# Store scheduling on the sync queue, and filler matmuls for the last image on the tensor engine

A Trainium2 kernel in raw Bass, reviewed for correctness before it was run.

## The reference

~~~python
import numpy as np
import jax
import jax.numpy as jnp
def _softmax(x, axis=-1):
    return jax.nn.softmax(x, axis=axis)
def _gelu(x):
    return jax.nn.gelu(x, approximate=True)
def _silu(x):
    return jax.nn.silu(x)
def _sigmoid(x):
    return jax.nn.sigmoid(x)
def _layernorm(x, axis=-1, eps=1e-5):
    m = jnp.mean(x, axis=axis, keepdims=True)
    v = jnp.var(x, axis=axis, keepdims=True)
    return (x - m) / jnp.sqrt(v + eps)
def _scatter_add(tgt, idx, src, axis=0):
    return tgt.at[idx].add(src)
def _segment_sum(src, seg, n):
    return jax.ops.segment_sum(src, seg, n)
kernel_name = 'mk_conv_seq_d1_conv_nchw256_f40d03'
def setup_inputs(seed: int = 0):
    np.random.seed(seed)
    _w = jnp.asarray
    def _rec_inputs():
        import jax
        import jax.numpy as jnp
        _gk = jax.random.key(seed)
        x = 7.22e-05 + 1 * jax.random.normal(jax.random.fold_in(_gk, 1), (16, 256, 64, 32), jnp.float32)
        return x
    x = _rec_inputs()
    def _L0_conv_setup():
        import jax, jax.numpy as jnp
        import numpy as np
        B, C, H, W = (16, 256, 64, 32)
        HID = C // 8
        NEG = -9000000000000000.0
        def _spatial_adj(h, w):
            ii, jj = np.meshgrid(np.arange(h), np.arange(w), indexing='ij')
            pi, pj = (ii.reshape(-1), jj.reshape(-1))
            di = np.abs(pi[:, None] - pi[None, :])
            dj = np.abs(pj[:, None] - pj[None, :])
            return (di <= 1) & (dj <= 1) & ~((di == 0) & (dj == 0))
        def _channel_adj(c):
            i = np.arange(c)
            return np.abs(i[:, None] - i[None, :]) == 1
        def _bn_relu(y, g, b, m, v):
            inv = g / jnp.sqrt(v + 1e-05)
            return jax.nn.relu(y * inv[:, None, None] + (b - m * inv)[:, None, None])
        key = jax.random.key(seed)
        ks = jax.random.split(key, 12)
        return {'x': jax.random.normal(ks[0], (B, C, H, W), dtype=jnp.float32), 'wa': jax.random.normal(ks[1], (HID, C), dtype=jnp.float32) * 0.05, 'ga': jax.random.uniform(ks[2], (HID,), dtype=jnp.float32) + 0.5, 'ba': jax.random.normal(ks[3], (HID,), dtype=jnp.float32) * 0.1, 'ma': jnp.zeros((HID,), dtype=jnp.float32), 'va': jnp.ones((HID,), dtype=jnp.float32), 'ws': jax.random.normal(ks[4], (HID, C), dtype=jnp.float32) * 0.05, 'gs': jax.random.uniform(ks[5], (HID,), dtype=jnp.float32) + 0.5, 'bs': jax.random.normal(ks[6], (HID,), dtype=jnp.float32) * 0.1, 'ms': jnp.zeros((HID,), dtype=jnp.float32), 'vs': jnp.ones((HID,), dtype=jnp.float32), 'gama': jax.random.uniform(ks[7], (1,), dtype=jnp.float32)}
    _L0_conv_all = _L0_conv_setup()
    _L0_conv_in = {k: v for k, v in _L0_conv_all.items() if k in ('wa', 'ga', 'ba', 'ma', 'va', 'ws', 'gs', 'bs', 'ms', 'vs', 'gama', )}
    del _L0_conv_all
    return {
        "x": x,
        "L0_conv_wa": _L0_conv_in["wa"],
        "L0_conv_ga": _L0_conv_in["ga"],
        "L0_conv_ba": _L0_conv_in["ba"],
        "L0_conv_ma": _L0_conv_in["ma"],
        "L0_conv_va": _L0_conv_in["va"],
        "L0_conv_ws": _L0_conv_in["ws"],
        "L0_conv_gs": _L0_conv_in["gs"],
        "L0_conv_bs": _L0_conv_in["bs"],
        "L0_conv_ms": _L0_conv_in["ms"],
        "L0_conv_vs": _L0_conv_in["vs"],
        "L0_conv_gama": _L0_conv_in["gama"],
    }
def reference(x, L0_conv_wa, L0_conv_ga, L0_conv_ba, L0_conv_ma, L0_conv_va, L0_conv_ws, L0_conv_gs, L0_conv_bs, L0_conv_ms, L0_conv_vs, L0_conv_gama):
    import jax
    import jax.numpy as jnp
    def _L0_conv_ref(x, wa, ga, ba, ma, va, ws, gs, bs, ms, vs, gama):
        import jax, jax.numpy as jnp
        import numpy as np
        B, C, H, W = (16, 256, 64, 32)
        HID = C // 8
        NEG = -9000000000000000.0
        def _spatial_adj(h, w):
            ii, jj = np.meshgrid(np.arange(h), np.arange(w), indexing='ij')
            pi, pj = (ii.reshape(-1), jj.reshape(-1))
            di = np.abs(pi[:, None] - pi[None, :])
            dj = np.abs(pj[:, None] - pj[None, :])
            return (di <= 1) & (dj <= 1) & ~((di == 0) & (dj == 0))
        def _channel_adj(c):
            i = np.arange(c)
            return np.abs(i[:, None] - i[None, :]) == 1
        def _bn_relu(y, g, b, m, v):
            inv = g / jnp.sqrt(v + 1e-05)
            return jax.nn.relu(y * inv[:, None, None] + (b - m * inv)[:, None, None])
        b, c, h, w = x.shape
        n = h * w
        adj = jnp.asarray(_spatial_adj(h, w))
        cadj = jnp.asarray(_channel_adj(c))
        alpha = _bn_relu(jnp.einsum('bchw,oc->bohw', x, wa), ga, ba, ma, va)
        sigma = _bn_relu(jnp.einsum('bchw,oc->bohw', x, ws), gs, bs, ms, vs)
        xf = x.reshape(b, c, n)
        af = alpha.reshape(b, -1, n)
        sf = sigma.reshape(b, -1, n)
        att = jnp.einsum('bkn,bkm->bnm', af, sf)
        att = jax.nn.softmax(jnp.where(adj, att, NEG), axis=2)
        h_s = jnp.einsum('bnm,bcm->bcn', att, xf).reshape(b, c, h, w)
        Gc = jnp.einsum('bcn,bdn->bcd', xf, xf)
        catt = jax.nn.softmax(jnp.where(cadj, Gc, NEG), axis=2)
        h_p = jnp.einsum('bcd,bdn->bcn', catt, xf).reshape(b, c, h, w)
        h_prime = jax.nn.elu(h_s + h_p)
        return (1.0 - gama) * x + gama * h_prime
    def _gn(v, G=32, eps=1e-5):
        B_, C_, H_, W_ = v.shape
        g = v.reshape(B_, G, C_ // G, H_, W_)
        m = jnp.mean(g, axis=(2, 3, 4), keepdims=True)
        s = jnp.var(g, axis=(2, 3, 4), keepdims=True)
        return ((g - m) / jnp.sqrt(s + eps)).reshape(v.shape)
    def _ln_c(v, eps=1e-6):
        m = jnp.mean(v, axis=1, keepdims=True)
        s = jnp.var(v, axis=1, keepdims=True)
        return (v - m) / jnp.sqrt(s + eps)
    def _ln_t(v, eps=1e-5):
        m = jnp.mean(v, axis=-1, keepdims=True)
        s = jnp.var(v, axis=-1, keepdims=True)
        return (v - m) / jnp.sqrt(s + eps)
    def _to_tokens(v):
        B_, C_, H_, W_ = v.shape
        return v.reshape(B_, C_, H_ * W_).transpose(0, 2, 1)
    def _from_tokens(t, like):
        B_, C_, H_, W_ = like.shape
        return t.transpose(0, 2, 1).reshape(B_, C_, H_, W_)
    x = _L0_conv_ref(x, L0_conv_wa, L0_conv_ga, L0_conv_ba, L0_conv_ma, L0_conv_va, L0_conv_ws, L0_conv_gs, L0_conv_bs, L0_conv_ms, L0_conv_vs, L0_conv_gama)
    return x
_drawn_inputs = setup_inputs
def setup_inputs(seed=0):
    import zlib
    import numpy as np
    out = dict(_drawn_inputs(seed))
    spreads = {'L0_conv_ma': (0.0, 0.1),
     'L0_conv_va': (1.0, 0.6),
     'L0_conv_ms': (0.0, 0.3),
     'L0_conv_vs': (1.0, 0.594)}
    factors = {}
    for name, (base, spread) in spreads.items():
        noise = np.random.default_rng([zlib.crc32(name.encode()), seed]).standard_normal(out[name].shape)
        drawn = base * np.exp(spread * noise) if base else spread * noise
        out[name] = jnp.asarray(drawn.astype(out[name].dtype))
    for name, factor in factors.items():
        out[name] = (out[name] * factor).astype(out[name].dtype)
    return out
~~~

## The kernel before

This version passed the check below.

~~~python
from contextlib import ExitStack
import concourse.bass as bass
from concourse import mybir
B, C, H, W = 16, 256, 64, 32
HID = C // 8
P = 128
HALF = C // P
N = H * W
QUARTERS = P // HID
QR = H // QUARTERS
QN = QR * W
WIN = 4 * W
KEYS = WIN // 2
GROUPS = N // WIN
GQ = GROUPS // QUARTERS
STEPS = B * QUARTERS
XBUFS = 3
KEYBUFS = 3
BLENDS = 4
NEG = -9000000000000000.0
TOP = 3.0e38
BLOCK = 64
BAND = BLOCK + 1
SHIFT = 96
SIDES, PAIRS, POWERS = 100, 104, 108
EVEN, ODD = 5 * KEYS, 4 * KEYS
HALVES = N // 2
C_ID, C_DOWN = 0, P
C_BAND = 2 * P
C_END = C_BAND + 3 * BAND
C_MASK = C_END + 4
C_ALL = C_MASK + 3 * WIN
TAIL = STEPS - 2
V_GAMA = 8
def graph_attention(nc, x, x_t, x_near, w_t, vectors, constants, out):
    fp32, bf16 = mybir.dt.float32, mybir.dt.bfloat16
    ALU = mybir.AluOpType
    ACT = mybir.ActivationFunctionType
    AX = mybir.AxisListType
    x_img = x.rearrange("b (p h) r w -> b p h (r w)", h=HALF)
    out_img = out.rearrange("b (p h) r w -> b p h (r w)", h=HALF)
    ctx = ExitStack()
    with ctx:
        def sb(name, shape, dt=fp32):
            return ctx.enter_context(nc.sbuf_tensor(name, shape, dt))
        def bank(name):
            return ctx.enter_context(nc.psum_tensor(name, [P, 512], fp32))
        def sem(name):
            return ctx.enter_context(nc.semaphore(name))
        xs = [sb(f"x{j}", [P, HALF, N + 4 * W]) for j in range(XBUFS)]
        near = [sb(f"near{j}", [P, QUARTERS, HALF, QN]) for j in range(2)]
        upper = [sb(f"upper{j}", [P, GROUPS + 1, C]) for j in range(KEYBUFS)]
        const = sb("const", [P, C_ALL])
        zeros_b = sb("zeros_b", [P, QN], bf16)
        wt = sb("wt", [P, HALF, 2 * HID])
        vec = sb("vec", [P, 9])
        bn = sb("bn", [P, 8, 2])
        mix = sb("mix", [P, 2])
        warm = sb("warm", [P, 1])
        query = [sb(f"query{j}", [P, QN]) for j in range(2)]
        key = [sb(f"key{j}", [P, 3 * KEYS + 2 * EVEN]) for j in range(2)]
        neg_max = [sb(f"neg_max{i}", [P, GQ]) for i in range(2)]
        row_sum = [sb(f"row_sum{i}", [P, GQ]) for i in range(2)]
        row_inv = [sb(f"row_inv{i}", [P, GQ]) for i in range(2)]
        probs = [sb(f"probs{i}", [P, GQ, WIN]) for i in range(2)]
        probs_t = [sb(f"probs_t{i}", [P, GQ * P]) for i in range(2)]
        band = sb("band", [P, 3, BAND])
        gram = sb("gram", [P, 1])
        pair_max = sb("pair_max", [P, 2])
        gram_d = sb("gram_d", [P, 2, 2])
        pair_sum = sb("pair_sum", [P, 2])
        pair_inv = sb("pair_inv", [P, 2])
        catt = sb("catt", [P, 2, 2])
        elu = [sb(f"elu{i}", [P, HALF, QN]) for i in range(2)]
        blend = [sb(f"blend{i}", [P, HALF, QN]) for i in range(BLENDS)]
        tr = bank("tr")
        score = [bank(f"score{i}") for i in range(2)]
        gb = bank("gb")
        pairs = gb[:, PAIRS:PAIRS + 4].rearrange("p (s l) -> p s l", l=2)
        powers = gb[:, POWERS:POWERS + 4].rearrange("p (s l) -> p s l", l=2)
        z = [[bank(f"z{i}{h}") for h in range(HALF)] for i in range(2)]
        def projections(b):
            return (gb, gb, gb) if b else (z[0][0], z[0][1], z[1][0])
        vec_in = sem("vec_in")
        wt_in = sem("wt_in")
        masks_in = sem("masks_in")
        ident_in = sem("ident_in")
        x_in = [[sem(f"x_in{j}{i}") for i in range(2)] for j in range(XBUFS)]
        near_in = [[sem(f"near_in{j}{q}") for q in range(QUARTERS)] for j in range(2)]
        upper_in = [[sem(f"upper_in{j}{i}") for i in range(2)] for j in range(KEYBUFS)]
        stored = [sem(f"stored{i}") for i in range(BLENDS)]
        pads_done = sem("pads_done")
        zeros_done = sem("zeros_done")
        bn_step = sem("bn_step")
        bn_var = sem("bn_var")
        bn_root = sem("bn_root")
        bn_done = sem("bn_done")
        z_open = sem("z_open")
        query_done = sem("query_done")
        query_out = sem("query_out")
        odd_done = sem("odd_done")
        odd_out = sem("odd_out")
        even_done = sem("even_done")
        even_out = sem("even_out")
        score_done = sem("score_done")
        max_done = sem("max_done")
        exp_done = sem("exp_done")
        inv_done = sem("inv_done")
        norm_done = sem("norm_done")
        pt_done = sem("pt_done")
        pt_out = sem("pt_out")
        gram_done = sem("gram_done")
        gram_step = sem("gram_step")
        gram_side = sem("gram_side")
        shift_done = sem("shift_done")
        gram_ready = sem("gram_ready")
        gram_exp = sem("gram_exp")
        catt_done = sem("catt_done")
        product_done = sem("product_done")
        mix_done = sem("mix_done")
        z_half = sem("z_half")
        z_done = sem("z_done")
        ez_done = sem("ez_done")
        elu_done = sem("elu_done")
        gama_done = sem("gama_done")
        keep_done = sem("keep_done")
        blend_done = sem("blend_done")
        tail_done = sem("tail_done")
        block = ctx.enter_context(nc.Block())
        ident = const[:, C_ID:C_ID + P]
        def real(s):
            return 0 <= s < STEPS
        def cols(q):
            return slice(W + q * QN, W + (q + 1) * QN)
        @block.sync
        def _(sp):
            def load_x(b, i):
                if b >= XBUFS:
                    s = (b - XBUFS) * QUARTERS + 2 * i + 1
                    sp.wait_ge(even_done, b - XBUFS + 1)
                    sp.wait_ge(product_done, 2 * s + 2)
                    sp.wait_ge(keep_done, s + 1)
                sp.dma_start(xs[b % XBUFS][:, :, W + i * HALVES:W + (i + 1) * HALVES],
                             x_img[b][:, :, i * HALVES:(i + 1) * HALVES]).then_inc(x_in[b % XBUFS][i], 16)
            def load_near(b, q):
                if b >= 2:
                    sp.wait_ge(mix_done, 2 * ((b - 2) * QUARTERS + q) + 2)
                sp.dma_start(near[b % 2][:, q, :, :], x_near[b, q]).then_inc(near_in[b % 2][q], 16)
            def load_by_key(b, i):
                if b >= KEYBUFS:
                    sp.wait_ge(z_done, (b - KEYBUFS) * QUARTERS + 2 * i + 2)
                part = slice(i * GROUPS // 2, (i + 1) * GROUPS // 2 + i)
                sp.dma_start(upper[b % KEYBUFS][:, part, :], x_t[b][:, part, :]).then_inc(upper_in[b % KEYBUFS][i], 16)
            def store(s):
                b, q = s // QUARTERS, s % QUARTERS
                if s < TAIL:
                    sp.wait_ge(blend_done, s + 1)
                    sp.dma_start(out_img[b, :, :, q * QN:(q + 1) * QN], blend[s % BLENDS][:, :, :])\
                        .then_inc(stored[s % BLENDS], 16)
                else:
                    for h in range(HALF):
                        sp.wait_ge(tail_done, 2 * (s - TAIL) + h + 1)
                        sp.dma_start(out_img[b, :, h, q * QN:(q + 1) * QN], blend[s % BLENDS][:, h, :])\
                            .then_inc(stored[s % BLENDS], 16)
            sp.dma_start(const[:, 0:C_BAND], constants[:, 0:C_BAND]).then_inc(ident_in, 16)
            load_x(0, 0)
            load_x(0, 1)
            load_by_key(0, 0)
            load_by_key(0, 1)
            sp.dma_start(const[:, C_BAND:], constants[:, C_BAND:]).then_inc(masks_in, 16)
            sp.wait_ge(odd_done, 1)
            load_near(0, 0)
            load_x(1, 0)
            load_x(1, 1)
            sp.wait_ge(score_done, 2)
            for q in range(1, QUARTERS):
                load_near(0, q)
            load_by_key(1, 0)
            for t in range(STEPS + 2):
                b, q = t // QUARTERS, t % QUARTERS
                if real(t):
                    sp.wait_ge(score_done, t - t % 2 + 2)
                    if t > 0:
                        sp.wait_ge(pt_done, t)
                if t == 1:
                    load_by_key(1, 1)
                if q % 2 == 1 and b + 2 < B:
                    load_by_key(b + 2, q // 2)
                if q % 2 == 0 and b + 2 < B:
                    load_x(b + 2, q // 2)
                if t > 0 and real(t):
                    sp.wait_ge(z_half, t)
                if b + 1 < B:
                    load_near(b + 1, q)
                if real(t - 2):
                    store(t - 2)
            for i in range(BLENDS):
                sp.wait_ge(stored[i], 16 * (STEPS // BLENDS + (i >= TAIL % BLENDS)))
        @block.gpsimd
        def _(pool):
            def keep_x(s):
                b, q = s // QUARTERS, s % QUARTERS
                if s == 0:
                    pool.wait_ge(bn_var, 1)
                pool.wait_ge(x_in[b % XBUFS][q // 2], 16 * (b // XBUFS + 1))
                if s >= BLENDS:
                    pool.wait_ge(stored[s % BLENDS], 16 * (s // BLENDS))
                nc.gpsimd.tensor_scalar(blend[s % BLENDS][:, :, :], xs[b % XBUFS][:, :, cols(q)], mix[:, 0:1],
                                        0.0 if s < TAIL else mix[:, 1:2],
                                        ALU.mult, ALU.add).then_inc(keep_done, 1)
            def add_elu(s):
                pool.wait_ge(elu_done, 2 * s + 2)
                nc.gpsimd.tensor_scalar(elu[s % 2][:, :, :], elu[s % 2][:, :, :], vec[:, V_GAMA:V_GAMA + 1], mix[:, 1:2],
                                        ALU.mult, ALU.add).then_inc(gama_done, 1)
                pool.wait_ge(keep_done, s + 1)
                pool.wait_ge(gama_done, s + 1)
                nc.gpsimd.tensor_tensor(blend[s % BLENDS][:, :, :], elu[s % 2][:, :, :], blend[s % BLENDS][:, :, :],
                                        ALU.add).then_inc(blend_done, 1)
            for j in range(XBUFS):
                nc.gpsimd.memset(xs[j][:, :, 0:W], 0.0).then_inc(pads_done, 1)
                nc.gpsimd.memset(xs[j][:, :, W + N:N + 2 * W], 0.0).then_inc(pads_done, 1)
            pool.wait_ge(bn_done, 1)
            for t in range(STEPS + 2):
                if real(t - 1):
                    keep_x(t - 1)
                if 0 <= t - 2 < TAIL:
                    add_elu(t - 2)
        @block.scalar
        def _(act):
            def move_query(b):
                act.wait_ge(query_done, b + 1)
                nc.scalar.activation(query[b % 2][:, :], projections(b)[0][:, :], ACT.Relu, bias=bn[:, 7, 0:1],
                                     scale=bn[:, 6, 0:1]).then_inc(query_out, 1)
            def move_odd(b):
                act.wait_ge(odd_done, b + 1)
                nc.scalar.activation(key[b % 2][:, EVEN:EVEN + ODD], projections(b)[1][:, 0:ODD], ACT.Relu,
                                     bias=bn[:, 7, 1:2], scale=bn[:, 6, 1:2]).then_inc(odd_out, 1)
            def move_even(b):
                act.wait_ge(even_done, b + 1)
                nc.scalar.activation(key[b % 2][:, 0:EVEN], projections(b)[2][:, 0:EVEN], ACT.Relu,
                                     bias=bn[:, 7, 1:2], scale=bn[:, 6, 1:2]).then_inc(even_out, 1)
            def exp_scores(s):
                act.wait_ge(max_done, s + 1)
                for v in range(GQ):
                    at = score[s % 2][:, v * WIN:(v + 1) * WIN]
                    last = nc.scalar.activation(at, at, ACT.Exp, bias=neg_max[s % 2][:, v:v + 1], scale=-1.0, accum_out=row_sum[s % 2][:, v:v + 1])
                last.then_inc(exp_done, 1)
            def exp_gram(b):
                act.wait_ge(gram_ready, b + 1)
                nc.scalar.activation(powers, gram_d[:, :, :], ACT.Exp).then_inc(gram_exp, 1)
            def move_probs(s):
                act.wait_ge(pt_done, s + 1)
                if s >= 2:
                    act.wait_ge(z_done, s - 1)
                nc.scalar.activation(probs_t[s % 2][:, :], tr[:, :], ACT.Copy).then_inc(pt_out, 1)
            def weigh_own(s, h):
                b, q = s // QUARTERS, s % QUARTERS
                act.wait_ge(catt_done, b + 1)
                if s < 2:
                    act.wait_ge(z_open, 1)
                if s >= 2:
                    act.wait_ge(elu_done, 2 * (s - 2) + h + 1)
                nc.scalar.activation(z[s % 2][h][:, :], xs[b % XBUFS][:, 1 - h, cols(q)], ACT.Identity,
                                     scale=catt[:, h, 1 - h:2 - h], bias=1.0).then_inc(product_done, 1)
            def exp_z(s, h):
                act.wait_ge(z_done, s + 1)
                if s >= 2:
                    act.wait_ge(blend_done, s - 1)
                nc.scalar.activation(elu[s % 2][:, h, :], z[s % 2][h][:, :], ACT.Exp, bias=-1.0)\
                    .then_inc(ez_done, 1)
            act.dma_start(vec[:, :], vectors).then_inc(vec_in, 16)
            act.dma_start(wt[:, :, :], w_t).then_inc(wt_in, 16)
            act.wait_ge(bn_var, 1)
            nc.scalar.activation(bn[:, 1, :], bn[:, 0, :], ACT.Sqrt).then_inc(bn_root, 1)
            nc.scalar.activation(warm[:, :], bn[:, 0, 0:1], ACT.Exp)
            act.wait_ge(bn_done, 1)
            move_query(0)
            move_odd(0)
            move_even(0)
            for t in range(STEPS + 2):
                b, q = t // QUARTERS, t % QUARTERS
                ahead = b + 1 < B
                if q == 1 and ahead:
                    move_odd(b + 1)
                if q == 3 and ahead:
                    move_even(b + 1)
                if q == 2 and real(t - 1):
                    move_probs(t - 1)
                for h in range(HALF):
                    if real(t - 2):
                        exp_z(t - 2, h)
                if q != 2 and real(t - 1):
                    move_probs(t - 1)
                if q == 0 and b < B:
                    exp_gram(b)
                if real(t):
                    exp_scores(t)
                for h in range(HALF):
                    if real(t):
                        weigh_own(t, h)
                if q == 1 and ahead:
                    move_query(b + 1)
        @block.vector
        def _(dve):
            steps = [0]
            def chain(ins):
                steps[0] += 1
                ins.then_inc(bn_step, 1)
                dve.wait_ge(bn_step, steps[0])
            gram_steps = [0]
            def then(ins):
                gram_steps[0] += 1
                ins.then_inc(gram_step, 1)
                dve.wait_ge(gram_step, gram_steps[0])
            def maxima(s):
                dve.wait_ge(score_done, s + 1)
                q = s % QUARTERS
                for v in range(GQ):
                    kind = 0 if q == 0 and v == 0 else 2 if q == QUARTERS - 1 and v == GQ - 1 else 1
                    mask = const[:, C_MASK + kind * WIN:C_MASK + (kind + 1) * WIN]
                    at = score[s % 2][:, v * WIN:(v + 1) * WIN]
                    last = nc.vector.tensor_tensor_reduce(at, at, mask, -1.0, TOP, ALU.add, ALU.min, neg_max[s % 2][:, v:v + 1])
                last.then_inc(max_done, 1)
            def normalise(s):
                dve.wait_ge(exp_done, s + 1)
                nc.vector.reciprocal(row_inv[s % 2][:, :], row_sum[s % 2][:, :]).then_inc(inv_done, 1)
                dve.wait_ge(inv_done, s + 1)
                if s >= 2:
                    dve.wait_ge(pt_done, s - 1)
                nc.vector.tensor_tensor(probs[s % 2][:, :, :], score[s % 2][:, :].rearrange("p (v m) -> p v m", m=WIN),
                                        row_inv[s % 2][:, :].unsqueeze(2).to_broadcast([P, GQ, WIN]),
                                        ALU.mult).then_inc(norm_done, 1)
            def mix_channels(s, h):
                b, q = s // QUARTERS, s % QUARTERS
                dve.wait_ge(near_in[b % 2][q], 16 * (b // 2 + 1))
                dve.wait_ge(product_done, 2 * s + h + 1)
                zh = z[s % 2][h]
                nc.vector.scalar_tensor_tensor(zh[:, :], near[b % 2][:, q, h, :], catt[:, h, h:h + 1],
                                               zh[:, :], ALU.mult, ALU.add).then_inc(mix_done, 1)
            def elu_out(s, h):
                dve.wait_ge(ez_done, 2 * s + h + 1)
                to = elu[s % 2][:, h, :] if s < TAIL else z[s % 2][h][:, :]
                nc.vector.scalar_tensor_tensor(to, elu[s % 2][:, h, :], 1.0, z[s % 2][h][:, :],
                                               ALU.min, ALU.max).then_inc(elu_done, 1)
            def add_tail(s, h):
                dve.wait_ge(elu_done, 2 * s + h + 1)
                dve.wait_ge(keep_done, s + 1)
                nc.vector.scalar_tensor_tensor(blend[s % BLENDS][:, h, :], z[s % 2][h][:, :], vec[:, V_GAMA:V_GAMA + 1],
                                               blend[s % BLENDS][:, h, :], ALU.mult, ALU.add).then_inc(tail_done, 1)
            def gram_pick(b):
                dve.wait_ge(gram_done, b + 1)
                then(nc.vector.tensor_tensor(band[:, :, :], const[:, C_BAND:C_BAND + 3 * BAND]
                                             .rearrange("p (l k) -> p l k", l=3),
                                             gb[:, 0:BAND].unsqueeze(1).to_broadcast([P, 3, BAND]),
                                             ALU.mult))
                then(nc.vector.reduce_sum(gb[:, SIDES:SIDES + 3], band[:, :, :], AX.X))
                nc.vector.tensor_copy(gram[:, :], gb[:, SIDES:SIDES + 1]).then_inc(gram_side, 1)
            def gram_softmax_in(b):
                dve.wait_ge(shift_done, b + 1)
                nc.vector.tensor_tensor(gb[:, PAIRS:PAIRS + 3], gb[:, SIDES:SIDES + 3], const[:, C_END:C_END + 3], ALU.add)
                then(nc.vector.tensor_tensor(gb[:, PAIRS + 3:PAIRS + 4], gb[:, SHIFT:SHIFT + 1],
                                             const[:, C_END + 3:C_END + 4], ALU.add))
                then(nc.vector.reduce_max(pair_max[:, :], pairs, AX.X))
                nc.vector.tensor_tensor(gram_d[:, :, :], pairs,
                                        pair_max[:, :].unsqueeze(2).to_broadcast([P, 2, 2]),
                                        ALU.subtract).then_inc(gram_ready, 1)
            def gram_softmax_out(b):
                dve.wait_ge(gram_exp, b + 1)
                then(nc.vector.reduce_sum(pair_sum[:, :], powers, AX.X))
                then(nc.vector.reciprocal(pair_inv[:, :], pair_sum[:, :]))
                nc.vector.tensor_tensor(catt[:, :, :], powers,
                                        pair_inv[:, :].unsqueeze(2).to_broadcast([P, 2, 2]),
                                        ALU.mult).then_inc(catt_done, 1)
            nc.vector.memset(zeros_b[:, :], 0.0).then_inc(zeros_done, 1)
            dve.wait_ge(vec_in, 16)
            part = vec[:, 0:8].rearrange("p (s n) -> p n s", s=2)
            chain(nc.vector.tensor_scalar(bn[:, 0, :], part[:, 3, :], 1e-5, None, ALU.add))
            nc.vector.tensor_scalar(mix[:, 0:1], vec[:, 8:9], -1.0, 1.0, ALU.mult, ALU.add)
            nc.vector.tensor_scalar(mix[:, 1:2], vec[:, 8:9], -1.0, None, ALU.mult).then_inc(bn_var, 1)
            dve.wait_ge(bn_root, 1)
            chain(nc.vector.reciprocal(bn[:, 2, :], bn[:, 1, :]))
            chain(nc.vector.tensor_tensor(bn[:, 3, :], bn[:, 0, :], bn[:, 2, :], ALU.mult))
            chain(nc.vector.tensor_tensor(bn[:, 4, :], bn[:, 1, :], bn[:, 3, :], ALU.add))
            chain(nc.vector.tensor_scalar(bn[:, 3, :], bn[:, 4, :], 0.5, None, ALU.mult))
            chain(nc.vector.reciprocal(bn[:, 5, :], bn[:, 3, :]))
            chain(nc.vector.tensor_tensor(bn[:, 6, :], part[:, 0, :], bn[:, 5, :], ALU.mult))
            chain(nc.vector.tensor_tensor(bn[:, 2, :], part[:, 2, :], bn[:, 6, :], ALU.mult))
            nc.vector.tensor_tensor(bn[:, 7, :], part[:, 1, :], bn[:, 2, :], ALU.subtract).then_inc(bn_done, 1)
            dve.wait_ge(masks_in, 16)
            gram_pick(0)
            for t in range(STEPS + 2):
                b, q = t // QUARTERS, t % QUARTERS
                ahead = b + 1 < B
                if q > 0 and real(t):
                    maxima(t)
                for h in range(HALF):
                    if real(t - 2):
                        elu_out(t - 2, h)
                    if TAIL <= t - 2 < STEPS:
                        add_tail(t - 2, h)
                    if q == 0 and h == 0 and b < B:
                        gram_softmax_in(b)
                        maxima(t)
                        gram_softmax_out(b)
                if q == 3 and ahead:
                    gram_pick(b + 1)
                if real(t):
                    normalise(t)
                for h in range(HALF):
                    if real(t):
                        mix_channels(t, h)
        @block.tensor
        def _(pe):
            def mm(o, l, r, start, stop, **kw):
                return nc.tensor.matmul(o, l, r, start=start, stop=stop, skip_group_check=True, **kw)
            def project_query(b):
                xb = xs[b % XBUFS]
                if b > 0:
                    pe.wait_ge(odd_out, b + 1)
                for h in range(HALF):
                    for q in range(QUARTERS):
                        last = mm(projections(b)[0][q * HID:(q + 1) * HID, :], wt[:, h, 0:HID], xb[:, h, cols(q)],
                                  h == 0, h == HALF - 1, tile_position=(0, q * HID))
                last.then_inc(query_done, 1)
            def project_odd(b):
                xb, pj = xs[b % XBUFS], projections(b)[1]
                for i in range(2):
                    pe.wait_ge(x_in[b % XBUFS][i], 16 * (b // XBUFS + 1))
                if b > 0:
                    pe.wait_ge(catt_done, b)
                for h in range(HALF):
                    for q in range(QUARTERS):
                        odd = xb[:, h, q * QN + 2 * W:(q + 1) * QN + 2 * W].rearrange("p (v m) -> p v m", m=WIN)[:, :, 0:KEYS]
                        last = mm(pj[q * HID:(q + 1) * HID, 0:ODD], wt[:, h, HID:], odd,
                                  h == 0, h == HALF - 1, tile_position=(0, q * HID))
                last.then_inc(odd_done, 1)
            def project_even(b):
                xb = xs[b % XBUFS]
                if b > 0:
                    pe.wait_ge(query_out, b + 1)
                for h in range(HALF):
                    for q in range(QUARTERS):
                        even = xb[:, h, q * QN:(q + 1) * QN + WIN].rearrange("p (v m) -> p v m", m=WIN)[:, :, 0:KEYS]
                        last = mm(projections(b)[2][q * HID:(q + 1) * HID, 0:EVEN], wt[:, h, HID:], even,
                                  h == 0, h == HALF - 1, tile_position=(0, q * HID))
                last.then_inc(even_done, 1)
            def gram_band(b):
                if b > 0:
                    pe.wait_ge(even_out, b + 1)
                for i in range(2):
                    pe.wait_ge(upper_in[b % KEYBUFS][i], 16 * (b // KEYBUFS + 1))
                for g in range(GROUPS + 1):
                    keys = upper[b % KEYBUFS][0:P if g < GROUPS else KEYS, g, :]
                    for blk in range(P // BLOCK):
                        mine, other = blk * BLOCK, P + blk * BLOCK - 1
                        last = mm(gb[mine:mine + BLOCK, 0:BAND], keys[:, mine:mine + BLOCK], keys[:, other:other + BAND],
                                  g == 0, g == GROUPS, tile_position=(0, mine))
                last.then_inc(gram_done, 1)
            def shift_gram(b):
                pe.wait_ge(gram_side, b + 1)
                mm(gb[:, SHIFT:SHIFT + 1], const[:, C_DOWN:C_DOWN + P], gram[:, 0:1], True, True)\
                    .then_inc(shift_done, 1)
            def scores(s):
                b, q = s // QUARTERS, s % QUARTERS
                pe.wait_ge(even_out, b + 1)
                if s > 0:
                    pe.wait_ge(norm_done, s)
                for v in range(GQ):
                    for c in range(2):
                        e0, step = (v + c) * KEYS, EVEN - c * KEYS
                        for i in range(2):
                            rows = slice((q + i) * HID, (q + i + 1) * HID)
                            keys = key[b % 2][rows, e0:e0 + 2 * step].rearrange("p (s m) -> p s m", m=step)[:, :, 0:KEYS]
                            last = mm(score[i][c * KEYS:(c + 1) * KEYS, v * WIN:(v + 1) * WIN],
                                      query[b % 2][rows, v * WIN + c * KEYS:v * WIN + (c + 1) * KEYS], keys,
                                      True, True, tile_position=((q + i) * HID, c * KEYS))
                last.then_inc(score_done, 2)
            def transpose_probs(s):
                pe.wait_ge(norm_done, s + 1)
                if s > 0:
                    pe.wait_ge(pt_out, s)
                for v in range(GQ):
                    last = nc.tensor.transpose(tr[:, v * P:(v + 1) * P], probs[s % 2][:, v, :], ident)
                last.then_inc(pt_done, 1)
            def z_sums(s, phase):
                b, q = s // QUARTERS, s % QUARTERS
                if phase == 0:
                    pe.wait_ge(pt_out, s + 1)
                    pe.wait_ge(mix_done, 2 * s + 2)
                else:
                    pe.wait_ge(z_half, s + 1)
                pt = probs_t[s % 2]
                def add(row, h, g, lo, hi):
                    return mm(z[s % 2][h][:, lo:hi], upper[b % KEYBUFS][row:row + KEYS, GQ * q + g, h * P:(h + 1) * P],
                              pt[row:row + KEYS, lo:hi], False, True, tile_position=(row, 0))
                even, odd = phase, 1 - phase
                add(0, even, 0, 0, KEYS)
                for g in range(GQ):
                    add(64, odd, g, g * WIN, (g + 1) * WIN)
                    last = add(0, even, g + 1, g * WIN + KEYS, min((g + 1) * WIN + KEYS, QN))
                last.then_inc(z_done if phase else z_half, 1)
            pe.wait_ge(zeros_done, 1)
            for _ in range(34):
                mm(z[1][1][:, :], zeros_b[:, 0:P], zeros_b[:, :], True, True)
            pe.wait_ge(pads_done, 2 * XBUFS)
            pe.wait_ge(wt_in, 16)
            project_odd(0)
            project_query(0)
            project_even(0)
            gram_band(0)
            pe.wait_ge(even_out, 1)
            for i in range(2):
                for h in range(HALF):
                    last = mm(z[i][h][:, :], zeros_b[:, 0:P], zeros_b[:, :], True, True)
            last.then_inc(z_open, 1)
            pe.wait_ge(ident_in, 16)
            for t in range(STEPS + 1):
                b, q = t // QUARTERS, t % QUARTERS
                ahead = b + 1 < B
                if real(t - 1):
                    transpose_probs(t - 1)
                if q == 0 and b < B:
                    shift_gram(b)
                if q % 2 == 0 and real(t):
                    scores(t)
                if q == 1 and ahead:
                    project_query(b + 1)
                if q == 3 and ahead:
                    gram_band(b + 1)
                if real(t - 1):
                    z_sums(t - 1, 0)
                    z_sums(t - 1, 1)
                if q == 0 and ahead:
                    project_odd(b + 1)
                if q == 2 and ahead:
                    project_even(b + 1)
def shape_constants():
    import numpy as np
    const = np.zeros((P, C_ALL), np.float32)
    i = np.arange(P)
    const[i, C_ID + i] = 1.0
    const[i[1:], C_DOWN + i[:-1]] = 1.0
    const[i, C_BAND + i % BLOCK] = 1.0
    const[0, C_BAND] = 0.0
    for n in range(1, 3):
        const[i, C_BAND + n * BAND + i % BLOCK + 1] = 1.0
    const[0, C_END] = NEG
    const[P - 1, C_END + 3] = NEG
    kind, query_row, query_col = i // KEYS, (i // W) % 2 + 1, i % W
    key_row, key_col = np.arange(WIN) // W, np.arange(WIN) % W
    key_row = (key_row + 2 * kind[:, None]) % 4
    di = abs(query_row[:, None] - key_row)
    dj = abs(query_col[:, None] - key_col)
    near = (di <= 1) & (dj <= 1) & ~((di == 0) & (dj == 0))
    for n in range(3):
        inside = np.ones((P, WIN), bool)
        if n == 0:
            inside &= ~((kind[:, None] == 0) & (key_row == 0))
        if n == 2:
            inside &= ~((kind[:, None] == 1) & (key_row == 3))
        const[:, C_MASK + n * WIN:C_MASK + (n + 1) * WIN] = np.where(near & inside, 0.0, NEG)
    return const
def kernel(**inputs):
    import numpy as np
    import concourse.bacc as bacc
    from concourse.bass_utils import run_bass_kernel_spmd
    a = {name.replace("L0_conv_", ""): np.asarray(v) for name, v in inputs.items()}
    w_t = np.concatenate([a["wa"], a["ws"]], axis=0).T.reshape(P, HALF, 2 * HID)
    norms = np.stack([a[n + s] for s in "as" for n in "gbmv"], axis=1)
    vectors = np.concatenate([np.tile(norms, (QUARTERS, 1)), np.tile(a["gama"].reshape(1, 1), (P, 1))], axis=1)
    keys = np.pad(a["x"].reshape(B, C, N), ((0, 0), (0, 0), (W, (GROUPS + 1) * WIN - W - N)))
    keys = keys.reshape(B, P, HALF, GROUPS + 1, WIN).transpose(0, 4, 3, 2, 1).reshape(B, WIN, GROUPS + 1, C)
    beside = np.pad(a["x"].reshape(B, C, N), ((0, 0), (1, 1), (0, 0)))
    beside = np.stack([beside[:, 0:C:2], beside[:, 3:C + 2:2]], axis=2)
    beside = beside.reshape(B, P, HALF, QUARTERS, QN).transpose(0, 3, 1, 2, 4)
    arrays = {"x_dram": a["x"], "x_t_dram": keys, "x_near_dram": beside, "w_dram": w_t, "vectors_dram": vectors,
              "constants_dram": shape_constants()}
    arrays = {name: np.ascontiguousarray(v) for name, v in arrays.items()}
    nc = bacc.Bacc("TRN2", target_bir_lowering=False, num_devices=1)
    args = [nc.dram_tensor(name, v.shape, mybir.dt.from_np(v.dtype), kind="ExternalInput").ap()
            for name, v in arrays.items()]
    out = nc.dram_tensor("out_dram", (B, C, H, W), mybir.dt.float32, kind="ExternalOutput").ap()
    graph_attention(nc, *args, out)
    result = run_bass_kernel_spmd(nc, [arrays], core_ids=[0])
    return result.results[0]["out_dram"]
~~~

## The change

The output stores are issued one trip later, and ahead of the wait for the first half of the attention sums, so a finished blend tile leaves before the next neighbour load is queued. The last store follows the loop. On the tensor engine, short runs of zero matmuls into the bank `gb`, which is free once the last image's channel attention exists, fill the idle gaps of the last four steps and keep the array's clock up.

~~~diff
--- before.py
+++ after.py
@@ -187,14 +187,15 @@
                 if q % 2 == 1 and b + 2 < B:
                     load_by_key(b + 2, q // 2)
                 if q % 2 == 0 and b + 2 < B:
                     load_x(b + 2, q // 2)
+                if real(t - 3):
+                    store(t - 3)
                 if t > 0 and real(t):
                     sp.wait_ge(z_half, t)
                 if b + 1 < B:
                     load_near(b + 1, q)
-                if real(t - 2):
-                    store(t - 2)
+            store(STEPS - 1)
             for i in range(BLENDS):
                 sp.wait_ge(stored[i], 16 * (STEPS // BLENDS + (i >= TAIL % BLENDS)))
         @block.gpsimd
         def _(pool):
@@ -498,8 +499,12 @@
                 for g in range(GQ):
                     add(64, odd, g, g * WIN, (g + 1) * WIN)
                     last = add(0, even, g + 1, g * WIN + KEYS, min((g + 1) * WIN + KEYS, QN))
                 last.then_inc(z_done if phase else z_half, 1)
+            def keep_warm(times):
+                pe.wait_ge(catt_done, B)
+                for _ in range(times):
+                    mm(gb[:, :], zeros_b[:, 0:P], zeros_b[:, :], True, True)
             pe.wait_ge(zeros_done, 1)
             for _ in range(34):
                 mm(z[1][1][:, :], zeros_b[:, 0:P], zeros_b[:, :], True, True)
             pe.wait_ge(pads_done, 2 * XBUFS)
@@ -526,15 +531,19 @@
                 if q == 1 and ahead:
                     project_query(b + 1)
                 if q == 3 and ahead:
                     gram_band(b + 1)
+                if t > STEPS - QUARTERS and (q % 2 == 1 or t == STEPS):
+                    keep_warm(3)
                 if real(t - 1):
                     z_sums(t - 1, 0)
                     z_sums(t - 1, 1)
                 if q == 0 and ahead:
                     project_odd(b + 1)
                 if q == 2 and ahead:
                     project_even(b + 1)
+                if b == B - 1:
+                    keep_warm(4)
 def shape_constants():
     import numpy as np
     const = np.zeros((P, C_ALL), np.float32)
     i = np.arange(P)
~~~

## The check

The check is the build for the chip, then a run in the instruction-level simulator with its race detector on. The run must end, and the outputs must be finite and agree with the reference within bounds. The ways it can end:

A. it passes
B. a data race: two accesses to the same memory (SBUF, PSUM or DRAM) that nothing orders, a PSUM bank conflict among them
C. a semaphore race: a wait that different increments can meet, or an increment or clear that is not ordered with a wait and can change what the wait sees
D. deadlock or hang: instructions wait on each other for ever, whether the build finds the cycle, the simulator stops, or the run times out
E. NaN or inf turns up in an output or on the way
F. wrong values: finite, but they differ from the reference by more than the check allows
G. a read of memory that was never written or still holds another tile's data, or an access out of bounds
H. the build refuses the kernel: no space, an operand or instruction that the hardware rules do not allow, or a check of the builder such as low-precision accumulation
I. the chip stops the program with an error

## The review, before the run

**Bank `gb` under `keep_warm`.** This is the riskiest part, because PE now writes all 512 columns of a bank that ACT and DVE also use.

- The other users are the projections of images 1 to 15, `gram_band`, `shift_gram`, `gram_pick`, `gram_softmax_in`, `exp_gram` (which writes `powers`) and `gram_softmax_out`.
- The last of these for image 15 is the multiply into `catt`, which carries `.then_inc(catt_done, 1)`. It increments once per image, so `pe.wait_ge(catt_done, B)` with B = 16 means that this read has completed.
- ACT's write of `powers` lies before it through `gram_exp`. DVE's earlier reads lie before it through `then(...)` and DVE order. ACT's last projection read lies before it through `even_out`.
- Nothing touches `gb` afterwards. `gram_pick(b + 1)` needs `ahead`; `exp_gram` and `gram_softmax_in` need `b < B` with q = 0, so t = 60 is their last trip.
- `project_odd(b)` already relied on `pe.wait_ge(catt_done, b)` to reuse the same bank.

**Can `keep_warm` block PE?** The calls fall at the end of t = 60, 61, 62, 63 and before `z_sums` at t = 61, 63, 64. Only the one ending t = 60 can really wait.

- The sixteenth `catt_done` needs `shift_gram(15)`, `scores(60)` (because `maxima(60)` stands before `gram_softmax_out(15)`), `transpose_probs(59)` (ACT runs `move_probs(59)` before `exp_gram(15)`) and `z_sums(58)` for `exp_z(58, h)`.
- PE issues all four before that call. `b == B - 1` and not an earlier image guards it, so there is no cycle.

**Operands.** `zeros_b[:, 0:P]` by `zeros_b[:, :]` gives 128 by 512 fp32, exactly one bank, the same form as the 34 opening matmuls. `zeros_b` is written once, before `zeros_done`. The `start=True` flag clears bits in `gb` only; the `z` banks keep the set bits that `z_sums` needs to accumulate.

**Stores, count.** `store(t - 3)` over t = 0 to 65 gives s = 0 to 62, and `store(STEPS - 1)` gives 63. `stored[0]` and `stored[1]` receive 16 DMAs each. `stored[2]` and `stored[3]` receive 15 plus two halves, which is 17. The final wait, `16 * (STEPS // BLENDS + (i >= TAIL % BLENDS))`, asks for 256 and 272, which match.

**Stores, reuse of `blend`.** `keep_x(s)` waits for `stored[s % BLENDS]` at `16 * (s // BLENDS)`, so store s-4 has landed. That store is now issued in SP trip s-1, and `keep_x(s)` runs in Pool trip s+1. The next increment of that semaphore comes only after `keep_x(s)`, so no wait can be met by a different store. The two tail halves sharing one semaphore are waited for only in full.

**Deadlock through SP.** In trip t, `store(t - 3)` needs `blend_done` t-2, that is `add_elu(t-3)` in Pool trip t-1.

- Before it stands `keep_x(t-2)`, which needs store t-6 from SP trip t-3.
- `add_elu(t-3)` needs `elu_out(t-3)` in DVE trip t-1, `exp_z(t-3)` in ACT trip t-1 and `z_sums(t-3)` in PE trip t-2.
- `load_x` in trip t needs `keep_x(t-3)`, hence store t-7 from SP trip t-4.
- The near tile for step t-1 came from SP trip t-5. The load now behind the store is first used by `mix_channels(t+4)`.

Every edge points to an earlier trip. For the tail, `store(62)` runs at t = 65 and `store(63)` after it. Both wait on `tail_done`, which DVE raises in its trips 64 and 65 with help only from SP's earlier trips.

**Did a load lean on the old store position?** No. `load_x` waits on `even_done`, `product_done` and `keep_done`; `load_by_key` on `z_done`; `load_near` on `mix_done`. These cover all readers of their buffers by themselves.

**Numerics and uninitialised reads.** No value read by the output changes. Nobody reads the zeros in `gb`.

The place that deserves least trust is the first `keep_warm(4)` at t = 60, the only new wait that can stall PE. The order of the PE code closes it.

A 95%, B 1.5%, C 0.5%, D 1.5%, E 0.2%, F 0.5%, G 0.2%, H 0.5%, I 0.1%

Forecast: A

## The result

The version passed the check. It also gave the right result on a Trainium2 chip.

## An earlier try

An earlier version of this change failed with a data race:

~~~text
PsumBankConflict: PSUM bank conflict (core 0): PE WRITE(gb) and the earlier DVE READ(gb) both use PSUM bank 3, partitions 0-31, and nothing orders them: the earlier instruction is DVE instruction #1017 and engine PE is only synchronized with DVE instructions through #1001. Two engines may not access one 2048-byte PSUM bank within the same 32-partition quadrant at the same time, reads included and whether or not their bytes overlap (here partitions 0-127 on DVE and 0-127 on PE): the bank is one single-ported RAM per partition and the hardware does not arbitrate. On trn2 the NEFF runs to completion and NRT reports TRAINIUM_NC_ERROR_TYPE_PSUM_COLLISION (NRT_EXEC_COMPLETED_WITH_ERR, code 1004), a colliding read can return corrupted data and a colliding Activation or DVE write is mostly dropped; measured for every pairing of a PE write, an Activation read or write and a DVE read or write in one block, clean across quadrants and across banks. Order the two with a semaphore wait, or put them on different banks. (neuron-cc's scheduler fences such pairs, in a pass concourse does not run; Tile serializes the accesses to each PSUM bank.)
[cut]
~~~

From that version to this one:

~~~diff
--- before.py
+++ after.py
@@ -500,8 +500,9 @@
                     add(64, odd, g, g * WIN, (g + 1) * WIN)
                     last = add(0, even, g + 1, g * WIN + KEYS, min((g + 1) * WIN + KEYS, QN))
                 last.then_inc(z_done if phase else z_half, 1)
-            def keep_warm():
-                for _ in range(4):
+            def keep_warm(times):
+                pe.wait_ge(catt_done, B)
+                for _ in range(times):
                     mm(gb[:, :], zeros_b[:, 0:P], zeros_b[:, :], True, True)
             pe.wait_ge(zeros_done, 1)
             for _ in range(34):
@@ -531,6 +532,8 @@
                     project_query(b + 1)
                 if q == 3 and ahead:
                     gram_band(b + 1)
+                if t > STEPS - QUARTERS and (q % 2 == 1 or t == STEPS):
+                    keep_warm(3)
                 if real(t - 1):
                     z_sums(t - 1, 0)
                     z_sums(t - 1, 1)
@@ -538,8 +541,8 @@
                     project_odd(b + 1)
                 if q == 2 and ahead:
                     project_even(b + 1)
-                if b == B - 1 and q < QUARTERS - 1:
-                    keep_warm()
+                if b == B - 1:
+                    keep_warm(4)
 def shape_constants():
     import numpy as np
     const = np.zeros((P, C_ALL), np.float32)
~~~

## Which parts matter

Each of these was run through the same check:

- the change without its part at lines 191 to 191 (from `if t > 0 and real(t):`) of the kernel before: deadlocked ("DeadlockException: Deadlock detected! / simulate(): machine quiescent with 14 timeline(s) still parked — deadlock: /   core 0 I-116: parked on SemWait { wait: SyncWait { sync_type: semaphore, id: 157, ant_name: Some("z_half"), wait_mode: sem_ge_imm, wait_value: Some(7), wait_reg: None }, receive_overhead_ns: 0 }")
- the change without its part at lines 195 to 196 (from `if real(t - 2):`) of the kernel before: failed with a data race ("RaceCondition: Single-core race (core 0) / WRITE(out_dram) without proper synchronization with prior op WRITE(out_dram) that updates stored0 to 16, but this WRITE only waited on stored0 >= 0. Both are SDMA packets (numbered per (queue, engine) ring, over the whole run, in the order their producers registered them): prior is packets on HWDGE queue of SP (qSPDynamicHW) engines 0,1,2,3,4,5,6,7,8,9,10,11,12,13,14,15 (#20 on engine 0); current is packets on HWDGE queue of SP (qSPDynamicHW) engines 0,1,2,3,4,5,6,7,8,9,10,11,12,13,14,15 (#22 on engine 0): same ")

## Why

**Filler matmuls into `gb`.** This place decided the earlier try. There, `keep_warm` had no wait, and the run stopped with a PSUM bank conflict: PE wrote `gb`, DVE had read it at #1017, and PE was synchronized only through #1001.

The numbers fit a count. PE's last tie to DVE before the first filler is `pe.wait_ge(mix_done, 2 * s + 2)` in `z_sums(59, 0)`, which reaches `mix_channels(59, 1)`. Number DVE's compute instructions from 1 at the `zeros_b` memset, leave the waits out, and count each `tensor_tensor_reduce` as two, the operation and the write of its accumulator. Then `mix_channels(59, 1)` is #1001, `elu_out(58, 0)` is #1002, `gram_softmax_in(15)` takes #1003 to #1006, `maxima(60)` takes #1007 to #1014, and #1017 is the multiply that reads `powers` into `catt`. That the tool numbers this way is inferred from both numbers matching.

The current version has `pe.wait_ge(catt_done, B)`. The sixteenth increment sits on the multiply that reads `powers` into `catt`, the last DVE access to `gb`. ACT's write of `powers` lies before it through `gram_exp`. No engine but PE touches the bank afterwards: `gram_pick(b + 1)` needs `ahead`, and t = 60 is the last trip with q = 0 and `b < B`. A threshold of B - 1 would already be met by image 14 and would order nothing for image 15 (not run).

**The new wait and progress.** The first `keep_warm(4)` ends PE trip 60. In PE's code order, `transpose_probs(59)`, `shift_gram(15)`, `scores(60)` and `z_sums(59, ...)` all come before it. DVE needs `shift_done` 16 and `score_done` 61 to reach the multiply, and both come from those earlier calls.

DVE also runs `elu_out(58, 0)` first. That needs `exp_z(58, 0)`, which waits for `blend_done` 57, from `add_elu(56)` in Pool trip 58. In front of that stands `keep_x(57)`, which needs store 53, issued in SP trip 56. Nothing in this chain lies behind the waiting PE call. Had the call stood before `shift_gram(15)`, PE would wait on DVE while DVE waited on PE's later `shift_done` (not run).

**Moved stores.** Two runs show that the added `store(t - 3)` and the removed `store(t - 2)` belong together.

Without the addition, only the last store is left, and the run deadlocked with a wait on `z_half` for 7. The code gives this chain:

- Pool reaches `keep_x(4)` in trip 5 and waits for `stored[0]` at 16, which nobody raises.
- So `add_elu(3)`, later in that trip, never runs.
- ACT trip 7 waits in `exp_z(5, 0)` for `blend_done` 4, ahead of `move_probs(6)`.
- PE trip 7 waits in `z_sums(6, 0)` for `pt_out` 7.
- SP trip 7 waits for `z_half` 7.

Without the removal, each of the tiles 0 to 62 is stored twice, and the run failed with a race of two writes to `out_dram` that raise `stored0`.

With both parts, `store(t - 3)` covers 0 to 62 and `store(STEPS - 1)` covers 63. The totals of 256 and 272 match the closing waits. `store(s - 4)` goes out in SP trip s - 1, and `keep_x(s)` waits for it in Pool trip s + 1.

**Not settled.** Leaving out the final `store(STEPS - 1)` alone, or the added `keep_warm(3)` calls, was not run. Nothing shown says whether the fillers or the store order save any time.

## On a chip

The version gave the right result on a Trainium2 chip, so that run leaves no doubt about its values. Whether the fillers keep the array's clock up is open: the Trainium skill, "TensorE: Matmul & The Clock Gate", says the clock follows a free-running activity window, so it takes a measurement on the chip to tell, and none is shown.

## The review in hindsight

The forecast was right. The step that decided it was to name the last reader of `gb`, the multiply that raises `catt_done`, and to match `pe.wait_ge(catt_done, B)` to it. The earlier try failed for want of exactly that wait. The deadlock check of the call ending t = 60 also put the holder before the waiter in PE's code, though it left out the branch through `blend_done` 57 and store 53, which the code closes as well.

One sentence claims too much: "Every edge points to an earlier trip." Everything listed with it does lie before SP trip t, but the edges from `add_elu(t-3)` to `elu_out(t-3)` to `exp_z(t-3)` stay within trip t-1. SP also waits in trip t for `pt_done` and `z_half` values, and for even t a `score_done` value, that PE raises in its own trip t. Those waits are older than the change, and they close no cycle because PE's trip does not wait, directly or through another engine, for SP's same trip.

## What to carry to other kernels

When an engine gets filler work into a bank thought to be free, find the last access to that bank by every other engine and wait on the increment that this access carries, or on one that this access lies before through other waits (as ACT's write of `powers` lies before `catt_done` through `gram_exp`). Writing bytes that nobody will read can still make a bank conflict. Then check, in the waiting engine's own code order, that everything the awaited instruction needs from this engine, directly or through other engines, was issued before the wait. When a store moves between trips, add and remove it together and recount its semaphore: one run without the new place deadlocked, and one with both places raced on the output.
